# A change to a kernel

A Trainium2 kernel in Tile. Each change is traced through the code before it is run; then its result is given, and at the end why.

## The inputs

From the reference program:

~~~python
kernel_name = 'mk_cond_resid_d4_seqx_r4_77dd00'
~~~

The reference program's inputs, by name, type and shape:

~~~text
x: float32 [8, 256, 1024]
itok_B_0_7: int32 [8]
condB_coeff: float32 [8]
itok_B_3_7: int32 [8]
mask_Bx4096x4096_ik1: int32 [8, 1024, 1024]
L0_cond_W: float32 [1024, 1024]
L0_cond_Wr: float32 [8, 1024]
L0_cond_A: float32 [8, 16, 1024]
L0_cond_B: float32 [8, 1024, 16]
L1_cond_W: float32 [1024, 1024]
L1_cond_b: float32 [1024]
L2_cond_weight: float32 [8, 1024, 1024]
L3_cond_A: float32 [8, 1024, 16]
L3_cond_B: float32 [8, 16, 1024]
~~~

## The kernel

This version passes the check below.

~~~python
from contextlib import ExitStack
import concourse.bass as bass
import concourse.tile as tile
from concourse import mybir
from concourse.masks import make_identity
from concourse._compat import with_exitstack
F32 = mybir.dt.float32
FR = mybir.dt.float32r
I32 = mybir.dt.int32
AF = mybir.ActivationFunctionType
ALU = mybir.AluOpType
AX = mybir.AxisListType
P = 128
NB = 8
T = 256
N = 2 * T
K = 8
E = 8
R = 16
HI_AHEAD = 4
LO_AHEAD = 3
LOAD_AHEAD = 9
MERGE_AHEAD = 7
ADDED = 4
RAW_BUFS = 9
WARM = 10
LAGS = {("L1", 6, 1): 2, ("L1", 7, 0): 2, ("L1", 7, 1): 3, ("L2", 0, 0): 3, ("L2", 0, 1): 2}
@with_exitstack
def kernel_body(ctx: ExitStack, tc: tile.TileContext, x, lang, coeff, ids,
                           mask, w0, wr, la, lb, w1, b1, w2, a3, b3, out):
    nc = tc.nc
    PS = bass.MemoryType.PSUM
    ctx.enter_context(tc.manual_schedule())
    cst = ctx.enter_context(tc.tile_pool(name="cst", bufs=1))
    reg = ctx.enter_context(tc.tile_pool(name="reg", bufs=1))
    rawp = ctx.enter_context(tc.tile_pool(name="raw", bufs=RAW_BUFS))
    wp = ctx.enter_context(tc.tile_pool(name="w", bufs=4))
    l3p = ctx.enter_context(tc.tile_pool(name="l3", bufs=2))
    gp = ctx.enter_context(tc.tile_pool(name="g", bufs=1))
    ps = ctx.enter_context(tc.tile_pool(name="ps", bufs=2, space=PS))
    aux = ctx.enter_context(tc.tile_pool(name="aux", bufs=1, space=PS))
    dram = ctx.enter_context(tc.tile_pool(name="dram", bufs=1, space=bass.MemoryType.DRAM))
    f32 = lambda ap: ap.bitcast(F32)
    mm = nc.tensor.matmul
    copy = nc.scalar.copy
    def tt(o, a, b, op):
        nc.vector.tensor_tensor(o, a, b, op)
    def bank(n, name):
        return aux.tile([P, N], F32, tag=f"ax{n}", name=name)
    def region(n, name, shape, dtype):
        return reg.tile(shape, dtype, tag=f"r{n}", name=name)
    hl_tile = lambda n, name: region(n, name, [P, K, 2, 2, T], FR)
    wrs = cst.tile([P, K, 32], F32, name="wrs")
    zeros = gp.tile([P, N], F32, tag="lg", name="zeros", bufs=3)[:, :P]
    nc.vector.memset(zeros, 0.0)
    ident = cst.tile([P, P], F32, name="ident")
    make_identity(nc, ident)
    rev = cst.tile([P, 1, E], F32, name="rev")
    for e in range(E):
        nc.gpsimd.memset(rev[:, :, e:e + 1], float(E - e))
    sel = cst.tile([P, R], F32, name="sel")
    nc.vector.tensor_copy(sel, ident[:, :R])
    for g in range(1, 4):
        tt(sel, sel, ident[:, 32 * g:32 * g + R], ALU.add)
    sel4 = cst.tile([P, 192], FR, name="sel4")
    nc.vector.memset(f32(sel4), 0.0)
    nc.vector.tensor_copy(sel4[:, 64:128].rearrange("p (c r) -> p c r", r=R),
                          sel.rearrange("p (o r) -> p o r", o=1).to_broadcast([P, 4, R]))
    sel_of = [sel4[:, 64:192], sel4[:, 0:128]]
    low_a = cst.tile([P, 1], F32, name="low_a")
    low_r = cst.tile([P, 1], F32, name="low_r")
    for t, w in ((low_a, R), (low_r, 2 * R)):
        nc.vector.tensor_reduce(
            t, ident.rearrange("p (a b c) -> p a b c", b=2, c=w)[:, :, 1, :], AX.XY, ALU.add)
        nc.vector.tensor_scalar(t, t, -1.0, None, ALU.mult)
    lang_i = cst.tile([P, NB], I32, name="lang_i")
    c_sb = cst.tile([P, NB], F32, name="c_sb")
    ids_raw = cst.tile([1, NB], I32, name="ids_raw")
    b1_sb = cst.tile([P, K], F32, name="b1_sb")
    bias = cst.tile([P, NB // 2, E], F32, name="bias")
    c2 = cst.tile([P, NB], F32, name="c2")
    negc = cst.tile([P, NB], F32, name="negc")
    ids_sb = cst.tile([1, NB], I32, name="ids_sb")
    lang_f = cst.tile([P, NB], F32, name="lang_f")
    neg = cst.tile([1, NB], F32, name="neg")
    idf = cst.tile([1, NB], F32, name="idf")
    cst.tile([P, 8], F32, name="fill")
    lbs = [cst.tile([P, K * P], FR, name=f"lb{n}") for n in range(2)]
    def load_constants():
        nc.sync.dma_start(lang_i, lang.rearrange("(a b) -> a b", a=1).to_broadcast([P, NB]))
        nc.sync.dma_start(c_sb, coeff.rearrange("(a b) -> a b", a=1).to_broadcast([P, NB]))
        nc.sync.dma_start(ids_raw, ids.rearrange("(a b) -> a b", a=1))
        nc.sync.dma_start(b1_sb, b1)
    def constants():
        nc.vector.tensor_scalar(lang_f, lang_i, -1.0, float(E), ALU.mult, ALU.add)
        for b in range(2):
            r = slice(64 * b, 64 * b + 64)
            tt(bias[r], rev[r].to_broadcast([64, NB // 2, E]),
               lang_f[r].rearrange("p (q b o) -> p b q o", b=2, o=1)[:, b]
               .to_broadcast([64, NB // 2, E]), ALU.is_equal)
        nc.vector.tensor_scalar(bias, bias, 5.0, None, ALU.mult)
        nc.vector.tensor_scalar(c2, c_sb, 2.0, None, ALU.mult)
        nc.vector.tensor_scalar(negc, c_sb, -1.0, None, ALU.mult)
        nc.vector.tensor_scalar(neg, ids_raw, 0.0, float(E), ALU.is_lt, ALU.mult)
        tt(idf, ids_raw, neg, ALU.add)
        nc.vector.tensor_scalar(ids_sb, idf, 0.0, float(E - 1), ALU.max, ALU.min)
    adapters = {}
    def adapter(b):
        if b not in adapters:
            adapters[b] = nc.sync.value_load(ids_sb[0:1, b:b + 1], min_val=0, max_val=E - 1)
        return adapters[b]
    GA, GX, GC, GH = (None, None), (1, 2), (3, 1), (2, 3)
    slots = []
    items = []
    first = []
    def add_slot(slot, blocks):
        slots.append(slot)
        first.append(len(items))
        items.extend(blocks)
    L0_PRODUCTS = [("A11", "B11"), ("A12", "B21"), None, ("S1", "T1"), ("S4", "B22"),
                   ("S2", "T2"), ("S3", "T3"), ("A22", "T4")]
    for g in range(2):
        s = 0
        for pr in L0_PRODUCTS:
            for h in range(2):
                if pr is None:
                    quad = ("B12", "B22")[h]
                    add_slot(("L0", g, s, None), [("L0", g, quad, 0), ("L0", g, quad, 1)])
                else:
                    add_slot(("L0", g, s, None), [("L0", g, pr[1], h), ("L0", g, pr[0], h)])
                s += 1
        for q in (2 * g, 2 * g + 1):
            for m in range(K):
                for j in range(2):
                    add_slot(("L1", q, m, j), [("L1", q, m, j)])
            order = [(m, j) for m in range(K) for j in range(2)]
            if q == NB // 2 - 1:
                order[-6:] = [(m, j) for j in range(2) for m in range(K - 3, K)]
            for m, j in order:
                add_slot(("L2", q, m, j), [("L2", q, m, j)])
    units = [n for n, s in enumerate(slots) if s[0] != "L0"]
    pos = {slots[n]: i for i, n in enumerate(units)}
    def pair_of(g, j):
        return 2 * g + 1 - j
    X, G, W0, LA = {}, {}, {}, {}
    def quad(g, name):
        where = {"S1": "A21", "S2": "A11", "S3": "A21", "S4": "A12",
                 "T1": "B11", "T2": "B21", "T3": "B12", "T4": "B21"}.get(name, name)
        if where[0] == "A":
            return [W0[g, where, h] for h in range(2)]
        i, j = int(where[1]) - 1, int(where[2]) - 1
        return [X[g][:, j, 4 * i + 2 * h:4 * i + 2 * h + 2, :] for h in range(2)]
    raws, w1raw = {}, {}
    his, los = {}, {}
    def source(n):
        kind, q, m, j = items[n]
        if kind == "L0":
            return quad(q, m)[j]
        r = raws[n]
        return (f32(r) if kind == "L1" else r)
    def load_w0(g, name, h):
        i, j = int(name[1]) - 1, int(name[2]) - 1
        nc.sync.dma_start(W0[g, name, h], w0[i, 2 * j + h])
    def alloc_w0(g, name, h):
        W0[g, name, h] = rawp.tile([P, 2, 4 * P], F32, tag="raw", name=f"{name}{h}_{g}")
    def load_x(g, j, k0, k1):
        nc.sync.dma_start(X[g][:, j, k0:k1], x[pair_of(g, j)][:, k0:k1])
    def by_dma(q, m):
        return q % 2 == 0 and 2 * m < ADDED
    def load_unit(i):
        kind, q, m, j = slots[units[i]]
        n = first[units[i]]
        b = 2 * q + j
        if kind == "L1":
            if j == 0 and not by_dma(q, m):
                w = rawp.tile([P, K, P], F32, tag="w1", name=f"w1_{q}_{m}", bufs=2)
                nc.sync.dma_start(w, w1[m])
                w1raw[q, m] = w
            t = rawp.tile([P, K, P], I32, tag="raw", name=f"raw{n}")
            nc.sync.dma_start(t, mask[b, m])
        else:
            t = rawp.tile([P, K, P], F32, tag="raw", name=f"raw{n}")
            src = w2[bass.ds(adapter(b), 1), m]
            nc.sync.dma_start(t, src.rearrange("a p k c -> (a p) k c"))
        raws[n] = t
    def fold_block(t, eng=None):
        (eng or nc.gpsimd).tensor_tensor(t, t, ident, ALU.add)
    def fold_quad(t, h, eng=None):
        for k in range(2):
            c = (2 * h + k) * P
            fold_block(t[:, k, c:c + P], eng)
    folded = set()
    def fold(n):
        if n >= len(items) or n in folded:
            return
        folded.add(n)
        kind, q, m, j = items[n]
        if kind == "L2":
            fold_block(raws[n][:, m, :])
        elif kind == "L0" and m in ("A11", "A22"):
            fold_quad(W0[q, m, j], j)
    def merge_scale(n):
        _, q, m, j = items[n]
        b = 2 * q + j
        nc.scalar.activation(f32(raws[n]), raws[n], AF.Identity, bias=negc[:, b:b + 1],
                             scale=c2[:, b:b + 1])
    def merge_add(n):
        _, q, m, j = items[n]
        s = f32(raws[n])
        if by_dma(q, m):
            fold_block(s[:, m, :])
            nc.gpsimd.dma_start(s, w1[m], accum_op=ALU.add)
            return
        if j == 0:
            fold_block(w1raw[q, m][:, m, :])
        tt(s, s, w1raw[q, m], ALU.add)
    flat = lambda ap: ap.rearrange("p a b -> p (a b)")
    def prep_hi(n):
        if n not in his:
            his[n] = wp.tile([P, 1024], FR, tag="whi", name=f"whi{n}", bufs=HI_AHEAD + 1)
        return his[n]
    def prep_lo(n):
        if n not in los:
            los[n] = wp.tile([P, 1024], FR, tag="wlo", name=f"wlo{n}", bufs=LO_AHEAD + 1)
        return los[n]
    ready = dict(hi=4, lo=4)
    def highs(n):
        for i in range(ready["hi"], min(n + 1, len(items))):
            fold(i)
            copy(prep_hi(i), flat(source(i)))
        ready["hi"] = max(ready["hi"], n + 1)
    def lows(n):
        for i in range(ready["lo"], min(n + 1, len(items))):
            tt(prep_lo(i), flat(source(i)), f32(his[i]), ALU.subtract)
            if items[i][0] != "L0":
                raws.pop(i)
        ready["lo"] = max(ready["lo"], n + 1)
    pls = {}
    def logits(p):
        a, j = p // 2, 1 - p % 2
        if p == pair_of(1, 0):
            pls[p] = pls[p - 1][:, P:2 * P]
        else:
            pls[p] = bank(j, f"pl{p}")
        for k in range(K):
            for g in range(4):
                mm(pls[p][32 * g:32 * g + 32, :P], wrs[:, k, :],
                   X[a][:, j, k, g * P:(g + 1) * P], start=(k == 0), stop=(k == K - 1))
    gxs, routed = {}, {}
    def router(pairs):
        n4 = 4 * len(pairs)
        t = lambda nm, w: gp.tile([P, n4, w], F32, tag=nm, name=nm)
        lt = t("lt", 32)
        for i, p in enumerate(pairs):
            nc.vector.transpose(flat(lt[:, 4 * i:4 * i + 4]), pls.pop(p)[:, :P])
        lv = t("lv", E)
        np = len(pairs)
        tt(lv.rearrange("p (q n) e -> p q n e", q=np),
           lt.rearrange("p (q n) e -> p q n e", q=np)[:, :, :, :E],
           bias[:, pairs[0]:pairs[0] + np].rearrange("p q (o e) -> p q o e", o=1)
           .to_broadcast([P, np, 4, E]), ALU.add)
        revb = rev.to_broadcast([P, n4, E])
        def top(v, nm):
            mx = t(f"mx{nm}", 1)
            nc.vector.tensor_reduce(mx, v, AX.X, ALU.max)
            eq = t(f"eq{nm}", E)
            tt(eq, v, mx.to_broadcast([P, n4, E]), ALU.is_equal)
            tt(eq, eq, revb, ALU.mult)
            fi = t(f"fi{nm}", 1)
            nc.vector.tensor_reduce(fi, eq, AX.X, ALU.max)
            oh = t(f"oh{nm}", E)
            tt(oh, revb, fi.to_broadcast([P, n4, E]), ALU.is_equal)
            return mx, oh
        m1, oh1 = top(lv, "1")
        rest = t("rest", E)
        nc.vector.scalar_tensor_tensor(rest, oh1, -3.0e38, lv, ALU.mult, ALU.add)
        m2, oh2 = top(rest, "2")
        d = t("d", 1)
        tt(d, m2, m1, ALU.subtract)
        routed[tuple(pairs)] = lt, d, oh1, oh2
    def weigh(pairs):
        n4 = 4 * len(pairs)
        t = lambda nm, w: gp.tile([P, n4, w], F32, tag=nm, name=nm)
        lt, d, oh1, oh2 = routed.pop(tuple(pairs))
        ex = t("ex", 1)
        nc.scalar.activation(ex, d, AF.Exp)
        den = t("den", 1)
        nc.vector.tensor_scalar(den, ex, 1.0, 0.5, ALU.add, ALU.mult)
        wt1 = t("wt1", 1)
        nc.vector.reciprocal(wt1, den)
        wt2 = t("wt2", 1)
        tt(wt2, wt1, ex, ALU.mult)
        tt(oh1, oh1, wt1.to_broadcast([P, n4, E]), ALU.mult)
        tt(oh2, oh2, wt2.to_broadcast([P, n4, E]), ALU.mult)
        tt(lt[:, :, :E], oh1, oh2, ALU.add)
        for i, p in enumerate(pairs):
            gate4 = lt[:, 4 * i:4 * i + 4]
            if p == pair_of(0, 0):
                gxs[p] = gp.tile([P, 4 * E, R], F32, tag="lg", name=f"gx{p}", bufs=3)
                nc.vector.tensor_copy(gxs[p].rearrange("p (n e) r -> p n e r", n=4),
                                      gate4[:, :, :E].rearrange("p n (e o) -> p n e o", o=1)
                                      .to_broadcast([P, 4, E, R]))
                continue
            gxs[p] = gp.tile([P, P], F32, tag=f"gx{i}", name=f"gx{p}")
            nc.vector.transpose(gxs[p], flat(gate4))
    gts, gates, phs, by_expert = {}, {}, {}, {}
    def expand(p):
        by_expert[p] = dram.tile([E, N], F32, tag=f"gates{p}", name=f"gates{p}")
        gx = gxs.pop(p)
        for g in range(4):
            nc.sync.dma_start(by_expert[p][:, g * P:(g + 1) * P], gx[32 * g:32 * g + E])
    def gates_by_transpose(p):
        pg = bank(1 - p % 2, f"pg{p}")
        gx = gxs.pop(p)
        for n in range(4):
            nc.tensor.transpose(pg[:, n * P:(n + 1) * P],
                                gx[:, n * E:(n + 1) * E, :].rearrange("p e r -> p (e r)"),
                                ident)
        gts[p] = gp.tile([P, N], F32, tag="lg", name=f"gt{p}", bufs=3)
        copy(gts[p].rearrange("p (g n i) -> p n g i", g=4, n=4),
             pg.rearrange("p (n g i) -> p n g i", g=4, n=4))
    def gates_by_rank(p):
        gts[p] = gp.tile([P, N], F32, tag="lg", name=f"gt{p}", bufs=3)
        src = by_expert.pop(p).rearrange("e (o t) -> e o t", o=1).to_broadcast([E, R, N])
        nc.sync.dma_start(gts[p], src)
    def split_gates(key, gt):
        hi = gp.tile([P, N], FR, tag="ghi", name="ghi", bufs=2)
        lo = gp.tile([P, N], FR, tag="glo", name="glo", bufs=2)
        copy(hi, gt)
        tt(lo, gt, f32(hi), ALU.subtract)
        gates[key] = hi, lo
    def gate(p):
        tt(gts[p], phs.pop(p), gts[p], ALU.mult)
    def gate_difference(g):
        a, b = (gts.pop(pair_of(g, j)) for j in range(2))
        tt(a, a, b, ALU.subtract)
        split_gates(("diff", g), a)
    l3, l3b, l3raw, xts = {}, {}, {}, {}
    def load_l3(b):
        if b % 2 == 0:
            l3raw[b // 2] = rawp.tile([P, K * P], F32, tag="w1", name=f"a3raw{b}", bufs=2)
        half = slice(64 * (b % 2), 64 * (b % 2) + 64)
        nc.sync.dma_start(l3raw[b // 2][half],
                          a3[bass.ds(adapter(b), 1)].rearrange("a r o -> (a r) o"))
        bt = l3p.tile([P, K, 32], F32, tag="b3", name=f"b3_{b}")
        nc.sync.dma_start(bt, b3[bass.ds(adapter(b), 1)].rearrange("a p k r -> (a p) k r"))
        l3b[b] = bt
    def low_rows(t, low, whole):
        nc.vector.scalar_tensor_tensor(t, f32(t), low, whole, ALU.mult, ALU.add)
    def prep_l3(q):
        raw = l3raw.pop(q)
        at = l3p.tile([P, K * P], FR, tag="a3", name=f"a3_{q}", bufs=1)
        copy(at, raw)
        low_rows(at, low_a, raw)
        l3[q] = at
    pbs, prs, sums = {}, {}, {}
    fillers = []
    def proj_pair(q, n):
        pb = bank(n, f"pb{q}")
        for j in range(2):
            b = 2 * q + j
            for k in range(K):
                c = 32 * (k % 4)
                mm(pb[c:c + 32, j * T:(j + 1) * T], l3b[b][:, k, :], xts[b][:, k, :],
                   start=(k < 4), stop=(k >= 4))
        hi = gp.tile([P, N], FR, tag="lg", name=f"pbhi{q}", bufs=3)
        lo = gp.tile([P, N], FR, tag="lg", name=f"pblo{q}", bufs=3)
        copy(hi, pb)
        tt(lo, pb, f32(hi), ALU.subtract)
        prs[q] = hi, lo
    def rank_pair(q, n, banks):
        hi, lo = prs.pop(q)
        pr = bank(n, f"pr{q}")
        for j in range(2):
            ts = slice(j * T, (j + 1) * T)
            mm(pr[:, ts], sel_of[j], hi[:, ts], start=True, stop=False)
            mm(pr[:, ts], sel_of[j], lo[:, ts], start=False, stop=True)
        rt = l3p.tile([P, N], FR, tag="rt", name=f"rt{q}", bufs=1)
        copy(rt, pr)
        low_rows(rt, low_r, pr)
        for m in range(0, K, 2):
            n2 = [banks[(m + i) % len(banks)] for i in range(2)]
            fillers.append(lambda m=m, n2=n2: finish_pair(q, m, rt, n2))
    stores = []
    def finish_pair(q, m, rt, n):
        xt2 = xts[q, 2]
        for i in range(2):
            po = bank(n[i], f"pf{q}_{m + i}")
            mm(po, l3[q][:, (m + i) * P:(m + i + 1) * P], rt, start=True, stop=True)
            xs = xt2[:, :, m + i, :]
            tt(xs, po.rearrange("p (b t) -> p b t", b=2), xs, ALU.add)
        for j in range(2):
            stores.append(lambda b=2 * q + j, xt=xt2[:, j]: nc.sync.dma_start(
                out[b, :, m:m + 2, :], xt[:, m:m + 2, :]))
    def leave(b, m, po):
        xt = xts[b]
        xs = xt[:, m:m + 2, :].rearrange("p m t -> p (m t)")
        tt(xs, po, xs, ALU.add)
        stores.append(lambda: nc.sync.dma_start(out[b, :, m:m + 2, :], xt[:, m:m + 2, :]))
    def finish(b, m, rt, n):
        at = l3[b // 2]
        po = bank(n, f"pf{b}_{m}")
        for i in range(2):
            mm(po[:, i * T:(i + 1) * T], at[:, (m + i) * P:(m + i + 1) * P], rt, start=True,
               stop=True)
        leave(b, m, po)
    def fill(n=1):
        for _ in range(min(n, len(fillers))):
            fillers.pop(0)()
    def store():
        while stores:
            stores.pop(0)()
    def proj(b, h, n):
        if h == 0:
            pbs[b] = bank(n, f"pb{b}")
        last = b == NB - 1
        for k in range(4 * h, 4 * h + 4):
            if last and k == K - 1:
                continue
            g = k % 4
            mm(pbs[b][32 * g:32 * g + 32, :T], l3b[b][:, k, :], xts[b][:, k, :],
               start=(h == 0), stop=(h == 1 or last and k == 3))
        if h == 1:
            pb = pbs.pop(b)
            pr = bank(n + 2, f"pr{b}")
            prs[b] = pr
            if last:
                raw = gp.tile([P, T], F32, tag="lg", name="pbraw", bufs=3)
                copy(raw, pb[:, :T])
                sums[b] = lambda: mm(pr[:, :T], f32(sel_of[1]), raw, start=True, stop=False)
                return
            hi = gp.tile([P, T], FR, tag="lg", name=f"pbhi{b}", bufs=3)
            lo = gp.tile([P, T], FR, tag="lg", name=f"pblo{b}", bufs=3)
            copy(hi, pb[:, :T])
            tt(lo, pb[:, :T], f32(hi), ALU.subtract)
            def both():
                mm(pr[:, :T], sel_of[0], hi, start=True, stop=False)
                mm(pr[:, :T], sel_of[0], lo, start=False, stop=True)
            sums[b] = both
    def parts_of_rank(b):
        pr = prs.pop(b)[:, :T]
        rt = l3p.tile([P, T], FR, tag="rt1", name=f"rt{b}", bufs=2)
        copy(rt, pr)
        low_rows(rt, low_r, pr)
        return rt
    b3_last = wrs[:, :4, :].rearrange("p a b -> p (a b)")
    def last_block():
        nc.vector.memset(b3_last[:, :64], 0.0)
        nc.vector.tensor_copy(b3_last[:, 64:].rearrange("p (c r) -> p c r", r=R),
                              l3b[NB - 1][:, K - 1:, :R].to_broadcast([P, 4, R]))
    def rank(b):
        sums.pop(b)()
        rt = parts_of_rank(b)
        for m in range(0, K, 2):
            fillers.append(lambda m=m: finish(b, m, rt, (0, 2)[m // 2 % 2]))
    def high_run(po, hi, xhl, j, early=(), mid=()):
        for k in range(K):
            c = slice(k * P, (k + 1) * P)
            link(po, hi[:, c], xhl[:, k, j].rearrange("p h t -> p (h t)"), start=(k == 0),
                 stop=False)
            if k == 1:
                for f in early:
                    f()
        for f in mid:
            f()
    def low_run(po, lo, xhl, j, late=()):
        for k in range(K):
            c = slice(k * P, (k + 1) * P)
            link(po[:, :T], lo[:, c], xhl[:, k, j, 0, :], start=False, stop=(k == K - 1))
        for f in late:
            f()
    def three(po, hi, lo, xhl, j, mid):
        for k in range(K):
            c = slice(k * P, (k + 1) * P)
            for h in range(2):
                mm(po, hi[:, c], xhl[:, k, j, h, :], start=(k + h == 0), stop=False)
        for f in mid:
            f()
        for k in range(K):
            c = slice(k * P, (k + 1) * P)
            mm(po, lo[:, c], xhl[:, k, j, 0, :], start=False, stop=(k == K - 1))
    hls = {}
    summed = []
    done = []
    def evacuate(between=None):
        ready_now = summed[:]
        pairs = done[:]
        summed.clear()
        done.clear()
        for xs, hi, lo in ready_now:
            copy(hi, xs)
        out_of = []
        for po, b1c, xs, hi, lo in pairs:
            if po.shape[-1] == T:
                copy(xs, po)
                continue
            if b1c is None:
                copy(xs, po[:, :, T:])
            else:
                xs = gp.tile([P, 2, T], F32, tag="sum", name="sum", bufs=2)[:, :po.shape[1]]
                nc.scalar.activation(xs, po[:, :, T:], AF.Identity, bias=b1c)
                summed.append((xs, hi, lo))
            out_of.append((po, xs))
        for xs, hi, lo in ready_now:
            tt(lo, xs, f32(hi), ALU.subtract)
        for po, xs in out_of:
            tt(xs, po[:, :, :T], xs, ALU.add)
        if between:
            between()
    mms = {}
    la_w = {}
    def c_block(g, name, t):
        i = {"C11": 0, "U1": 1, "C21": 1, "W": 2, "C12": 2, "V": 3, "C22": 3}[name]
        return G[g][:, i, 2 * t:2 * t + 2, :]
    def chain(g, n):
        mms[g] = [ps.tile([P, 2, N], F32, tag="mm", name=f"mm{g}_{n}_{t}") for t in range(2)]
    def link(*args, **kw):
        mm(*args, skip_group_check=True, **kw)
    def product(s, g, kks, start=False, lora=None, mid=(), order=range(4)):
        n = first[slot_of[g, s]]
        w = [t.rearrange("p (k c) -> p k c", k=2) for t in (his[n + 1], los[n + 1])]
        v = [t.rearrange("p (k c) -> p k c", k=2) for t in (his[n], los[n])]
        out_of = lambda m: mms[g][m // 2][:, m % 2, :]
        if lora:
            for hi in (True, False):
                for m in range(4):
                    lora(m, out_of(m), hi)
        for i, m in enumerate(order):
            o = out_of(m)
            c = slice(m * P, (m + 1) * P)
            if i == 2:
                for f in mid:
                    f()
            for k in kks:
                link(o, w[0][:, k, c], v[0][:, k], start=(start and k == 0), stop=False)
                link(o, w[0][:, k, c], v[1][:, k], start=False, stop=False)
            for k in kks:
                link(o, w[1][:, k, c], v[0][:, k], start=False, stop=(k == 1))
    def experts(g, p, n, k, kk):
        if k == 0:
            phs[p] = bank(3 - p % 2, f"ph{p}")
        v = [t.rearrange("p (k c) -> p k c", k=2) for t in (his[n], los[n])]
        hi, lo = (t[:, k % 4, :] for t in la_w[g, k // 4])
        mm(phs[p], hi, v[0][:, kk], start=(k == 0), stop=False)
        mm(phs[p], hi, v[1][:, kk], start=False, stop=False)
        mm(phs[p], lo, v[0][:, kk], start=False, stop=(k == K - 1))
    def lora(p, w):
        def part(m, o, high=None, stop=False):
            hi, lo = gates[p]
            if high is not False:
                link(o, w[0](m), hi, start=False, stop=False)
                link(o, w[1](m), hi, start=False, stop=False)
            if not high:
                link(o, w[0](m), lo, start=False, stop=stop)
        return part
    def lb_half(i):
        return [lambda m, t=t: t[:, (4 * i + m) * P:(4 * i + m + 1) * P] for t in lbs]
    slot_of = {(s[1], s[2]): n for n, s in enumerate(slots) if s[0] == "L0"}
    def la_parts(g, k0, k1):
        h = k0 // 4
        if (g, h) not in la_w:
            la_w[g, h] = [gp.tile([P, 4, P], FR, tag=tag, name=f"la{tag}", bufs=2)
                          for tag in ("ghi", "glo")]
        k = slice(k0 - 4 * h, k1 - 4 * h)
        raw = LA[g][:, k0:k1]
        hi, lo = la_w[g, h]
        copy(hi[:, k], raw)
        tt(lo[:, k], raw, f32(hi[:, k]), ALU.subtract)
    def sub(g, o, a, b, h):
        q = [flat(quad(g, n)[h]) for n in (o, a, b)]
        tt(q[0], q[1], q[2], ALU.subtract)
    def split_c(p, i):
        g = p // 2
        q, t = divmod(i, 2)
        src = c_block(g, f"C{q + 1}{2 - p % 2}", t).rearrange("p k (j t) -> p k j t", j=2)
        if i == 0:
            hls["L1", p] = hl_tile(GH[g], f"hl1_{p}")
        hl = hls["L1", p][:, 2 * i:2 * i + 2]
        copy(hl[:, :, :, 0, :], src)
        tt(hl[:, :, :, 1, :], src, f32(hl[:, :, :, 0, :]), ALU.subtract)
    def l0_works(g):
        p0, p1 = pair_of(g, 0), pair_of(g, 1)
        w = {}
        def at(s, *fs):
            w.setdefault(s, []).extend(fs)
        def add(name, h, src):
            nc.gpsimd.dma_start(quad(g, name)[h], src, accum_op=ALU.add)
        def s1_add(h):
            fold_quad(quad(g, "S1")[h], h)
            add("S1", h, w0[1, 2 + h])
        def s3_add(h):
            t = quad(g, "S3")[h]
            copy(flat(t), flat(quad(g, "S2")[h]))
            fold_quad(t, h)
            add("S3", h, w0[1, 2 + h])
        def s4_add(h):
            copy(flat(quad(g, "S4")[h]), flat(quad(g, "S2")[h]))
            add("S4", h, w0[0, 2 + h])
        def less(h, name, j, i):
            t = flat(quad(g, name)[h])
            nc.scalar.mul(t, t, -1.0)
            add(name, h, x[pair_of(g, j)][:, 4 * i + 2 * h:4 * i + 2 * h + 2])
        def both(f, *args):
            return [lambda h=h: f(h, *args) for h in range(2)]
        def subs(o, a, b):
            return [lambda h=h: sub(g, o, a, b, h) for h in range(2)]
        def lb_parts():
            copy(lbs[0], lb_raw)
            tt(lbs[1], lb_raw, f32(lbs[0]), ALU.subtract)
        if g == 0:
            at(1, constants, *both(s1_add))
            at(2, *both(less, "T1", 1, 0), lambda: router([p0]))
            at(3, lambda: weigh([p0]), lb_parts, lambda: sub(0, "S2", "A11", "S1", 0))
            at(4, *both(s4_add), lambda: gate(p0))
        else:
            at(0, *both(s1_add))
            at(1, *both(less, "T1", 1, 0))
            at(3, *subs("S2", "A11", "S1"))
            at(4, *both(s4_add), lambda: gate(p0))
        at(-5 if g else 4, lambda: split_gates(p0, gts[p0]))
        if g == 0:
            at(5, lambda: weigh([p1]), lambda: expand(p1))
        else:
            at(1, lambda: router([p1, p0]))
            at(2, lambda: weigh([p1, p0]), lambda: expand(p0), lambda: expand(p1))
            at(3, lambda: gates_by_rank(p0))
        at(6, lambda: gates_by_rank(p1))
        at(4 if g else 6, *both(less, "T3", 1, 1))
        t2 = subs("T2", "T1", "B22")
        at(7, t2[0], *both(s3_add))
        at(-8, lambda: gate(p1))
        at(8, lambda: split_gates(p1, gts[p1]), t2[1])
        at(10, lambda: gate_difference(g))
        for h in range(2):
            at(9 + h, lambda h=h: add("T4", h, x[p0][:, 4 + 2 * h:6 + 2 * h]))
        for i in range(4):
            at(12 + i, lambda i=i: split_c(p1, i))
        return w
    def l0_evacuate(g, s):
        for t in range(2):
            c = lambda name: c_block(g, name, t)
            m = mms[g][t] if g in mms else None
            if s == 2:
                copy(c("U1"), m)
            elif s == 6:
                copy(c("C11"), m)
            elif s == 8:
                tt(c("V"), m, c("U1"), ALU.add)
            elif s == 10:
                tt(c("W"), m, c("U1"), ALU.add)
            elif s == 12:
                tt(c("C12"), m, c("W"), ALU.add)
            elif s == 14:
                tt(c("C22"), m, c("V"), ALU.add)
            elif s == 16:
                tt(c("C21"), m, c("U1"), ALU.add)
    def l0_mids(g):
        p0, p1 = pair_of(g, 0), pair_of(g, 1)
        if g == 0:
            return {3: lambda: logits(p1), -3: lambda: [gates_by_transpose(p0), router([p1]),
                                                        sub(0, "S2", "A11", "S1", 1)]}
        mids = {0: lambda: [logits(p1), logits(p0), proj_pair(1, 0)],
                1: lambda: rank_pair(1, 1, (0, 1))}
        mids.update({s: lambda: fill(1) for s in (3, 4, 5, 7)})
        return mids
    def l0_main(g, s):
        p0, p1 = pair_of(g, 0), pair_of(g, 1)
        n = first[slot_of[g, s]]
        mids = l0_mids(g)
        mid = [mids.get(s, lambda: None)]
        if s in (0, 6, 10):
            chain(g, s)
        if s == 4 or s == 5:
            for h in range(2):
                for kk in range(2):
                    experts(g, p1, n + h, 4 * (s - 4) + 2 * h + kk, kk)
                if h == 0:
                    mid[0]()
            if s == 5:
                part = lora(p0, lb_half(0))
                for m in range(4):
                    part(m, mms[g][m // 2][:, m % 2, :], stop=True)
        else:
            loras = {9: (p1, 0), 13: (p1, 1), 15: (("diff", g), 1)}
            if s < 4:
                for kk in range(2):
                    experts(g, p0, n, 2 * s + kk, kk)
            part = lora(loras[s][0], lb_half(loras[s][1])) if s in loras else None
            product(s, g, range(2), start=(s in (0, 6, 10)), lora=part, mid=mid)
        if s:
            mids.get(-s, lambda: None)()
    def l0_slot(n):
        _, g, s, _ = slots[n]
        f = first[n]
        store()
        if s >= 7:
            load_unit(64 * g + s - 7)
        w = works[g]
        if s == 0 and g:
            G[g] = region(GC[g], f"c{g}", [P, 4, 4, N], F32)
        evacuate()
        l0_evacuate(g, s)
        if (g, s) == (0, 0):
            head()
        for work in w.get(-s, []) if s else []:
            work()
        if (g, s) == (0, 1):
            highs(5)
            lows(5)
            la_parts(0, 4, 8)
        highs(f + HI_AHEAD)
        fold(f + HI_AHEAD + 1)
        fold(f + HI_AHEAD + 2)
        lows(f + LO_AHEAD)
        for work in w.get(s, []):
            work()
        for u in merges.get(n, []):
            merge_add(u)
        if g or s > 1:
            l0_main(g, s)
        for u in merges.get(n + 1, []):
            merge_scale(u)
    def head():
        chain(0, 0)
        for s in range(2):
            v, w = 2 * s, 2 * s + 1
            def high(i, k, c0=0, c1=512):
                c = slice(512 * k + c0, 512 * k + c1)
                copy(prep_hi(i)[:, c], flat(source(i))[:, c])
            def low(i, k, c0=0, c1=512):
                c = slice(512 * k + c0, 512 * k + c1)
                tt(prep_lo(i)[:, c], flat(source(i))[:, c], f32(his[i])[:, c], ALU.subtract)
            for k in range(2):
                m = 2 * s + k
                block = W0[0, "A11", s][:, k, m * P:(m + 1) * P]
                high(v, k)
                order = [i for i in range(4) if i != m] + [m]
                rest = [(0, m * P), (m * P + P, 512)]
                if m == 0:
                    rest = [(P, 3 * P), (3 * P, 512)]
                rest = [c for c in rest if c[0] < c[1]]
                for c in rest:
                    high(w, k, *c)
                low(v, k)
                fold_block(block)
                high(w, k, m * P, m * P + P)
                for c in rest:
                    low(w, k, *c)
                low(w, k, m * P, m * P + P)
                la_parts(0, m, m + 1)
                if m == 3:
                    logits(1)
                    highs(4)
                product(s, 0, [k], start=(s == 0), order=order)
                experts(0, 1, v, m, k)
            folded.update((v, w))
    pos_tile = {}
    low_runs = []
    def is_joint(kind, q, m, u):
        return u < 10 if (q == 3 and kind == "L2") else (m < K - 1 or kind == "L2")
    def main(n):
        kind, q, m, j = slots[n]
        u = (pos[slots[n]]) % 16
        f = first[n]
        hi, lo = his.pop(f), los.pop(f)
        early, mid, late = [], [], []
        last = n == len(slots) - 1
        joint = is_joint(kind, q, m, u)
        h = u % 2 if joint else 0
        if h == 0:
            pos_tile[0] = ps.tile([P, 2, N], F32, tag="mm", name=f"po{n}")
        po = pos_tile[0][:, h, :]
        xh = hls[kind, q]
        if kind == "L1":
            if u == 0:
                hls["L2", q] = hl_tile(GX[q // 2], f"hl2_{q}")
        else:
            if u == 0:
                i = 2 - 2 * (q % 2)
                xt2 = G[q // 2][:, i:i + 2].rearrange(
                    "p j a (b t) -> p j (a b) t", b=2)
                xts[q, 2] = xt2
                xts[2 * q], xts[2 * q + 1] = xt2[:, 0], xt2[:, 1]
            if q % 2:
                if u == 1:
                    mid = [lambda: proj_pair(q - 1, 2)]
                if u == 3:
                    mid = [lambda: rank_pair(q - 1, 3, (2, 3, 0, 1))]
                if u in (5, 7):
                    mid = [lambda: fill(2)]
            if q == 3:
                b = NB - 1
                if u == 13:
                    mid = [lambda: proj(b - 1, 0, 0), lambda: proj(b - 1, 1, 0),
                           lambda: proj(b, 0, 1)]
                if u == 14:
                    early = [lambda: rank(b - 1)]
                    mid = [lambda: fill(2)]
        if last:
            po = po[:, :T]
            three(po, hi, lo, xh, j, mid=[lambda: proj(NB - 1, 1, 1), fill])
        else:
            high_run(po, hi, xh, j, early=early, mid=mid)
            low_runs.append(lambda: low_run(po, lo, xh, j, late=late))
        if joint and u % 2 == 0:
            return
        while low_runs:
            low_runs.pop(0)()
        js = slice(0, 2) if joint else slice(j, j + 1)
        po = pos_tile[0] if joint else pos_tile[0][:, :1, :]
        if last:
            po = po[:, :, :T]
        if kind == "L1":
            x2 = hls["L2", q][:, m, js]
            done.append((po, b1_sb[:, m:m + 1], None, x2[:, :, 0, :], x2[:, :, 1, :]))
        else:
            done.append((po, None, xts[q, 2][:, js, m, :], None, None))
    def side(n):
        kind, q, m, j = slots[n]
        if kind == "L1":
            return
        u = pos[slots[n]] % 16
        b = 2 * q
        if q % 2 == 0:
            if u < 2:
                load_l3(b + u)
            if u == 5:
                prep_l3(q)
            if u in (2, 5, 8, 11):
                split_c(q + 1, u // 3)
            return
        l, p = ((9, 10), (11, 12)) if q == 1 else ((4, 5), (9, 10))
        if u in l:
            load_l3(b + u - l[0])
        if u == p[1]:
            prep_l3(q)
        if q == 3 and u == p[1] + 1:
            last_block()
        if q == 1:
            if u == 0:
                X[1] = region(GX[1], "x1", [P, 2, K, N], F32)
            if u in (1, 3, 5, 7):
                k = 4 * (u // 2 % 2)
                load_x(1, u // 4, k, k + 4)
            if u == 10:
                LA[1] = place_la(2)
                nc.sync.dma_start(LA[1], la)
            if u in (14, 15):
                la_parts(1, 4 * (u - 14), 4 * (u - 14) + 4)
    def unit_slot(n):
        kind, q, m, j = slots[n]
        f = first[n]
        i = pos[slots[n]]
        g, ahead = divmod(i + LOAD_AHEAD, 64)
        if g == q // 2:
            load_unit(i + LOAD_AHEAD)
        elif g == 1 and ahead < 8:
            name, h = W0_LOADS[ahead]
            alloc_w0(1, name, h)
            load_w0(1, name, h)
        store()
        lag = LAGS.get((kind, m, j), 1)
        bulk = [lambda u=u: merge_add(u) for u in merges.get(n, [])]
        low = lambda: lows(f + LO_AHEAD + 1 - lag)
        behind = i % 2 and is_joint(kind, q, m, i % 16)
        if not behind:
            bulk.append(low)
        urgent = (m, kind) in ((0, "L1"), (0, "L2"), (K - 1, "L2"))
        if (kind, m, j) == ("L1", 0, 0):
            l0_evacuate(q // 2, 16) if q % 2 == 0 else None
        evacuate(bulk.pop(0) if bulk and not urgent else None)
        highs(f + HI_AHEAD)
        for work in bulk:
            work()
        fold(f + HI_AHEAD + 1)
        fold(f + HI_AHEAD + 2)
        side(n)
        main(n)
        if behind:
            low()
        for u in merges.get(n + 1, []):
            merge_scale(u)
    merges = {}
    for q in range(NB // 2):
        n0 = slots.index(("L1", q, 0, 0))
        M = MERGE_AHEAD
        for u in range(2 * K):
            n = n0 + (u - M if u < M else (u - M) * 12 // (2 * K - M))
            merges.setdefault(n, []).append(first[n0 + u])
    W0_LOADS = [(name, h) for name in ("A11", "A21", "A12", "A22") for h in range(2)]
    warm = bank(3, "warm")
    for n in range(WARM):
        mm(warm[:, :P], zeros, zeros, start=True, stop=True)
    X[0] = region(GX[0], "x0", [P, 2, K, N], F32)
    G[0] = region(GC[0], "c0", [P, 4, 4, N], F32)
    def place_la(i):
        return G[0][:, i, 0:2].rearrange("p a (b c) -> p (a b) c", c=P)
    LA[0] = place_la(0)
    lb_raw = G[0][:, 3, 0:2].rearrange("p a t -> p (a t)")
    for name, h in W0_LOADS:
        alloc_w0(0, name, h)
    for h in range(2):
        for k in range(2):
            m = 2 * h + k
            load_x(0, 0, m, m + 1)
            nc.sync.dma_start(W0[0, "A11", h][:, k], w0[0, h][:, k])
            if m % 2 == 0:
                k0, k1 = m, m + 2
                nc.sync.dma_start(LA[0][:, k0:k1], la[:, k0:k1])
    load_x(0, 0, 4, 6)
    load_x(0, 0, 6, 8)
    nc.sync.dma_start(wrs, wr)
    load_w0(0, "A12", 0)
    nc.sync.dma_start(LA[0][:, 4:8], la[:, 4:8])
    load_w0(0, "A12", 1)
    load_constants()
    for h in range(2):
        load_w0(0, "A21", h)
    load_x(0, 1, 0, 4)
    load_x(0, 1, 4, 8)
    nc.sync.dma_start(lb_raw, lb)
    for h in range(2):
        load_w0(0, "A22", h)
    works = [l0_works(g) for g in range(2)]
    for n in range(len(slots)):
        (l0_slot if slots[n][0] == "L0" else unit_slot)(n)
    evacuate()
    b = NB - 1
    at, xt = l3[b // 2], xts[b]
    sums.pop(b)()
    fill()
    store()
    mm(prs[b][:, :T], b3_last, xt[:, K - 1, :], start=False, stop=True)
    ends = [ps.tile([P, 2, N], F32, tag="mm", name=f"ends{i}") for i in range(2)]
    by_act = (K - 2, K - 1)
    place = {m: ends[0][:, i, :T] for i, m in enumerate(by_act)}
    for m in by_act:
        mm(place[m], ident, xt[:, m, :], start=True, stop=False)
    leave = [bank(n, f"po{b}_{n}") for n in (0, 1, 2)]
    half = lambda t, i: t[:, i * T:(i + 1) * T]
    place.update({0: half(leave[0], 0), 1: ends[1][:, 0, :T], 2: half(leave[1], 0),
                  3: half(leave[1], 1), 4: half(leave[2], 0), 5: half(leave[2], 1)})
    rt = parts_of_rank(b)
    for m in (0, 1, *by_act, 2, 3, 4, 5):
        mm(place[m], at[:, m * P:(m + 1) * P], rt, start=(m not in by_act), stop=True)
    def take(m0, m1, out_of, queue):
        xs = xt[:, m0:m1, :].rearrange("p m t -> p (m t)")
        tt(xs, out_of, xs, ALU.add)
        queue.dma_start(out[b, :, m0:m1, :], xt[:, m0:m1, :])
    take(0, 1, place[0], nc.sync)
    take(1, 2, place[1], nc.sync)
    for m in by_act:
        copy(xt[:, m, :], place[m])
    nc.scalar.dma_start(out[b, :, K - 2:K, :], xt[:, K - 2:K, :])
    take(2, 4, leave[1], nc.sync)
    take(4, 6, leave[2], nc.scalar)
def kernel(x, itok_B_0_7, condB_coeff, itok_B_3_7, mask_Bx4096x4096_ik1, L0_cond_W,
           L0_cond_Wr, L0_cond_A, L0_cond_B, L1_cond_W, L1_cond_b, L2_cond_weight,
           L3_cond_A, L3_cond_B):
    import numpy as np
    import concourse.bacc as bacc
    from concourse.bass_utils import run_bass_kernel_spmd
    def blocks(w):
        w = np.asarray(w)
        lead = w.shape[:-2]
        n = len(lead)
        w = w.reshape(*lead, K, P, K, P)
        return w.transpose(*range(n), n, n + 3, n + 2, n + 1)
    def quarter(w):
        out = np.zeros((*w.shape[:-1], 32), w.dtype)
        out[..., :w.shape[-1]] = w
        return out
    x = np.asarray(x)
    mk = np.asarray(mask_Bx4096x4096_ik1).reshape(NB, K, P, K, P)
    ins = {
        "x": x.reshape(NB // 2, 2 * T, K, P).transpose(0, 3, 2, 1),
        "lang": np.asarray(itok_B_0_7),
        "coeff": np.asarray(condB_coeff),
        "ids": np.asarray(itok_B_3_7),
        "mask": mk.transpose(0, 3, 2, 1, 4),
        "w0": np.asarray(L0_cond_W).reshape(2, 4 * P, K // 2, 2, P).transpose(0, 2, 4, 3, 1),
        "wr": quarter(np.asarray(L0_cond_Wr).reshape(E, K, P).transpose(2, 1, 0)),
        "la": np.asarray(L0_cond_A).reshape(E * R, K, P).transpose(2, 1, 0),
        "lb": np.asarray(L0_cond_B).transpose(0, 2, 1).reshape(E * R, K * P),
        "w1": blocks(L1_cond_W),
        "b1": np.asarray(L1_cond_b).reshape(K, P).T,
        "w2": blocks(L2_cond_weight),
        "a3": np.tile(np.asarray(L3_cond_A).transpose(0, 2, 1), (1, 4, 1)),
        "b3": quarter(np.asarray(L3_cond_B).reshape(E, R, K, P).transpose(0, 3, 2, 1)),
    }
    nc = bacc.Bacc("TRN2", target_bir_lowering=False, num_devices=1,
                   dynamic_dma_scratch_size=1024)
    arrays, args = {}, []
    for name, a in ins.items():
        a = np.ascontiguousarray(a)
        arrays[f"in_{name}"] = a
        args.append(nc.dram_tensor(f"in_{name}", a.shape, mybir.dt.from_np(a.dtype),
                                   kind="ExternalInput").ap())
    args.append(nc.dram_tensor("out_0", (NB, P, K, T), F32, kind="ExternalOutput").ap())
    with tile.TileContext(nc) as tc:
        kernel_body(tc, *args)
    r = run_bass_kernel_spmd(nc, [arrays], core_ids=[0])
    o = r.results[0]["out_0"]
    return np.ascontiguousarray(o.transpose(0, 3, 2, 1).reshape(NB, T, K * P))
~~~

## The check

Each version is built for the chip and then run in the instruction-level simulator with its race detector on. The run must end, and the outputs must be finite and agree with the reference within bounds. A version can fail by a data race, a semaphore race, a deadlock, NaN or inf, wrong values, a read of memory that it has not written, or a refusal by the build. The simulator fills memory that was never written with NaN and refuses most reads of bytes that still belong to an earlier tile. Tile gives a tile its slot at its first write; tiles of one tag take their slots in the order in which the code first writes them, while other ready work may be reordered; a deadlock over slots is found when the kernel is built. The race detector takes semaphore waits and drains, with what follows from them, as order. Queue order serves between TensorE's matmuls and transposes, except in the row-tile case below; on another engine it does not order a compute instruction's write after an earlier compute instruction's read, whatever the distance. It also counts as data races, when nothing orders them, two engines on one PSUM bank and 32-partition quadrant, reads included; two matmuls from different row tiles of one tiling mode into one bank and quadrant; and two Pool instructions in which different Q7 cores both read or both write the same 16 partitions, the cores being counted from each operand's start partition. A wait on an engine's compute instruction covers its earlier compute instructions. Most reads of SBUF or PSUM bytes last written under another tensor's name are refused, padding included.

## Change 1, to the kernel above

~~~diff
--- before.py
+++ after.py
@@ -453,20 +453,21 @@
         rt = parts_of_rank(b)
         for m in range(0, K, 2):
             fillers.append(lambda m=m: finish(b, m, rt, (0, 2)[m // 2 % 2]))
-    def high_run(po, hi, xhl, j, early=(), mid=()):
+    def high_run(po, hi, xhl, j, early=(), mid=(), first=True):
         for k in range(K):
             c = slice(k * P, (k + 1) * P)
-            link(po, hi[:, c], xhl[:, k, j].rearrange("p h t -> p (h t)"), start=(k == 0),
-                 stop=False)
+            link(po, hi[:, c], xhl[:, k, j].rearrange("p h t -> p (h t)"),
+                 start=(first and k == 0), stop=(not first and k == K - 1))
             if k == 1:
                 for f in early:
                     f()
         for f in mid:
             f()
-    def low_run(po, lo, xhl, j, late=()):
+    def low_run(po, lo, xhl, j, late=(), first=False):
         for k in range(K):
             c = slice(k * P, (k + 1) * P)
-            link(po[:, :T], lo[:, c], xhl[:, k, j, 0, :], start=False, stop=(k == K - 1))
+            link(po[:, :T], lo[:, c], xhl[:, k, j, 0, :], start=(first and k == 0),
+                 stop=(not first and k == K - 1))
         for f in late:
             f()
     def three(po, hi, lo, xhl, j, mid):
@@ -756,8 +757,13 @@
             folded.update((v, w))
     pos_tile = {}
     low_runs = []
+    high_runs = []
     def is_joint(kind, q, m, u):
         return u < 10 if (q == 3 and kind == "L2") else (m < K - 1 or kind == "L2")
+    def turned(kind, q, m, j, u):
+        if is_joint(kind, q, m, u):
+            return m % 2 == 1 if kind == "L1" else m % 2 == 0 and 0 < m < K - 1
+        return j == 0 if kind == "L1" else m < K - 1 and j == 1
     def main(n):
         kind, q, m, j = slots[n]
         u = (pos[slots[n]]) % 16
@@ -799,6 +805,12 @@
         if last:
             po = po[:, :T]
             three(po, hi, lo, xh, j, mid=[lambda: proj(NB - 1, 1, 1), fill])
+        elif turned(kind, q, m, j, u):
+            low_run(po, lo, xh, j, late=late, first=True)
+            high_runs.append(lambda: high_run(po, hi, xh, j, early=early, first=False))
+            if h or not joint:
+                for f in mid:
+                    f()
         else:
             high_run(po, hi, xh, j, early=early, mid=mid)
             low_runs.append(lambda: low_run(po, lo, xh, j, late=late))
@@ -806,6 +818,8 @@
             return
         while low_runs:
             low_runs.pop(0)()
+        while high_runs:
+            high_runs.pop(0)()
         js = slice(0, 2) if joint else slice(j, j + 1)
         po = pos_tile[0] if joint else pos_tile[0][:, :1, :]
         if last:
~~~

### Trace

1. The hunks in order.
   - `high_run` gains `first`. Start becomes `first and k == 0`, and stop becomes `not first and k == K - 1`. It writes one PSUM bank, `po` [128, 512] fp32.
   - `low_run` gains `first`, with start on `k == 0` when set. It writes columns 0..255 of the same bank.
   - `high_runs` (a list) and `turned` (a predicate) are new.
   - `main` gains a branch: low run at once, high run queued with `early`, then `mid` called if `h or not joint`.
   - The drain in `main` pops `high_runs` after `low_runs`. No tag, semaphore or shape changes.

2. Accumulation bits. Does a low run that starts on 256 columns leave the other 256 wrong? In `ps.tile([P, 2, N], F32)` each `h` plane is 2048 bytes, one bank. The Trainium skill's PSUM page says a first matmul clears the bits of the whole bank in the quadrants it writes, and a later matmul without the flag adds where the bit is set and overwrites where it is clear. The low run at k=0 clears 512 columns and sets 0..255. The high run at k=0 then adds to 0..255 and overwrites 256..511; k=1..7 add to all 512. The sums match the old order, and `link` carries `skip_group_check=True`. This closes.

3. Pairing. Can one joint pair mix the two orders? Up to u=9 in the last unit row, and for every other joint unit, u = 2m + j, and `turned` looks only at `kind` and `m` there. L1 pairs m=1,3,5 turn at u=(2,3), (6,7), (10,11). L2 pairs m=2,4,6 turn at u=(4,5), (8,9), (12,13), with m=6 not joint when q=3. Both banks are complete when the odd unit appends to `done`, because `high_runs` drains before that append.

4. Slots of `whi`, bufs 5. At an odd turned joint unit with item f, `highs(f + HI_AHEAD)` writes `whi{f+4}` before `main`. The live tiles are f-1, f, f+1, f+2, f+3, because f-1 is now read by the queued high run inside this `main`. Does that wait close a cycle? The copy on ScalarE waits for the TensorE high run of f-1. That run needs `whi{f-1}`, written units ago, and follows `low_run` of f. `los[f]` was covered when the preceding unit asked for index (f-1)+3 = f+2. Its PSUM tile was obtained at the even unit.

5. Same question with `mid` in front of that high run. Among odd turned joint units only u=5 with q odd has a `mid`: `fill(2)`, which is two `finish_pair` calls. They need `rt`, made at u=3, `l3[q-1]`, and aux banks 2, 3, 0, 1, whose former readers were issued earlier. ScalarE work placed after the blocked copy, such as `prep_l3` or `split_c` in `side`, feeds none of this. TensorE can reach the high run, so the copy waits without a cycle.

6. Slots of `wlo`, bufs 4. A turned low run reads `lo` earlier than before, so its release comes no later in the code. The odd joint units still call `low()` after `main`. Closed.

7. Hook order. Did `early` run before `mid` in the old code, and does it still? In the old `high_run`, `early` runs at `k == 1` and `mid` after k=7. In the new branch `mid` runs right after `low_run`, while `early` travels inside the queued lambda and runs only at the drain. A unit that has both hooks and is turned sees them swapped.

8. Find such a unit. For q=3, `order[-6:]` gives u=10 (5,0), 11 (6,0), 12 (7,0), 13 (5,1), 14 (6,1), 15 (7,1). At u=14, `is_joint` returns `u < 10`, false; `turned` returns `m < K - 1 and j == 1`, that is 6 < 7 and 1 == 1, true. Its hooks are `early = [lambda: rank(b - 1)]` and `mid = [lambda: fill(2)]`. Here h = 0 and joint is false, so `mid` is called at once.

9. Contents of `fillers` at that call. `rank_pair(2, 3, ...)` at u=3 appends four closures. u=5 is turned with h=1 and `fill(2)` removes two; u=7 has m=3, not turned, and `fill(2)` removes the other two. Nothing else appends before u=14: at u=13 `proj` sets only `sums`. So `fill(2)` evaluates `min(2, 0)` and does nothing.

10. What follows. The drained high run calls `rank(6)` at k=1, which appends four `finish(6, m, ...)` closures for m = 0, 2, 4, 6. The last unit, u=15, calls `fill` once through `three` and removes m=0. After the loop `fill()` removes m=2, then `store()` runs. No later line calls `fill`. The old count was 2 + 1 + 1 = 4; the new count is 0 + 1 + 1 = 2. The closures m=4 and m=6 are never called.

11. Consequence. Each `finish` calls `leave`, the only code that adds the final product for batch 6 and queues `out[b, :, m:m + 2, :]`. For b=6 that is the sole store path, since pair stores cover q = 0, 1, 2 and the tail's `take` calls write b=7 only. So `out[6, :, 4:8, :]` receives no DMA: 128 × 4 × 256 elements of `out_0` stay unwritten. Memory that was never written holds NaN in the simulator, so the fetched output is not finite.

12. The other nonjoint turned units. u=13 of q=3 has only `mid`: `proj` reads `xts[6]`, whose last block came from u=12 and was evacuated at u=13 before `main`; `proj(7, 0, 1)` reads m=0..3, long finished. L1 m=7, j=0 has no hooks. These close.

13. Weighing. The accumulation order holds and the `whi` wait forms no cycle on the printed lines. The two lost fillers are decided while the kernel is traced, so the fault is present on every schedule. The unwritten half of batch 6 should surface as NaN in the output; were the output buffer zeroed beforehand, the same fault would show as wrong values. A slot refusal by the builder is the lesser alternative.

Verdict before the run: it produces NaN or inf (chance of passing: 4 in 100).

### Result

The version produced NaN or inf.

~~~text
output 0 (8, 256, 1024): relative error nan (under 2e-2 is asked for); farthest at (6, 0, 512): nan for -2.0190725326538086; 131072 of 2097152 elements are not finite
~~~

## Trying a fix

Steps 8 to 11 found this fault. The message's 131072 elements are the 128 × 4 × 256 of step 11, and its farthest point, (6, 0, 512), is batch 6, feature 512 = 4 × 128, the first column of block m = 4.

~~~diff
--- before.py
+++ after.py
@@ -808,6 +808,7 @@
         elif turned(kind, q, m, j, u):
             low_run(po, lo, xh, j, late=late, first=True)
-            high_runs.append(lambda: high_run(po, hi, xh, j, early=early, first=False))
-            if h or not joint:
+            high_runs.append(lambda: high_run(po, hi, xh, j, early=early,
+                                              mid=() if joint else mid, first=False))
+            if h:
                 for f in mid:
                     f()
~~~

At u=14 `rank(6)` now appends four closures at k=1 and `fill(2)` after k=7 takes m=0 and m=2; u=15 and the tail take m=4 and m=6. The hooks of u=13 also move behind its high run, still ahead of `rank(6)`. No tile or slot is added. The remaining risk is a wrong value that the NaN hid, or a race in the calls that the patch moves or restores, which looks small since the accumulation order and slot waits hold. Chance of passing: 92 in 100.

The patched version passed the check.

The run confirms that, with `mid` behind the high run, the output is whole, and the check finds no second fault; the patched version was not run on a chip. The patch cures the fault. It gives up hooks between the low and high runs at u=13 and u=14; moving u=13 was not tested alone. A longer drain of `fillers` after the loop, in place of the tail's `fill()`, should also have served; it was not run. An odd joint turned unit with both hooks would still swap them, and an even joint turned unit would never call its `mid`, but neither exists here.

## Why change 1 failed

The deciding rule is the check's: memory never written holds NaN, and an output element without a store is such memory. A closure in `fillers` makes its store only when `fill` calls it, and `min(n, len(fillers))` lets an early call pass silently. Before the change `high_run` kept `early` ahead of `mid` within one unit. A chip would be harmed: the code issues no store there (not run).

The trace in hindsight. The verdict was right. Steps 8 to 10 decided it, and they hold: u=14 is the turned unit with both hooks, and the count of drained closures falls from four to two. In step 9, `proj` also sets `pbs` and `prs`; it appends nothing to `fillers`, so the count stands. The result settles step 13's doubt between NaN and finite wrong values, and shows that no build refusal came first. The patched version keeps the turned pairs of steps 2 to 6, which supports their closings in the simulator.

To carry over. When a change moves a call that fills a work list, or one that drains it, check their order again, and count the closures appended and called through to the end.
